# Reassigning which expert-output pair of each group is scaled on ScalarE and summed on GpSimd, and moving those steps in the schedule

A Trainium2 kernel in raw Bass, reviewed for correctness before it was run.

## The reference

~~~python
import numpy as np
import jax
import jax.numpy as jnp
def _softmax(x, axis=-1):
    return jax.nn.softmax(x, axis=axis)
def _gelu(x):
    return jax.nn.gelu(x, approximate=True)
def _silu(x):
    return jax.nn.silu(x)
def _sigmoid(x):
    return jax.nn.sigmoid(x)
def _layernorm(x, axis=-1, eps=1e-05):
    m = jnp.mean(x, axis=axis, keepdims=True)
    v = jnp.var(x, axis=axis, keepdims=True)
    return (x - m) / jnp.sqrt(v + eps)
def _scatter_add(tgt, idx, src, axis=0):
    return tgt.at[idx].add(src)
def _segment_sum(src, seg, n):
    return jax.ops.segment_sum(src, seg, n)
kernel_name = 'mk_flamingo_gated_d1_seqx_r8_f94d82'
def setup_inputs(seed: int=0):
    np.random.seed(seed)
    _w = jnp.asarray
    def _rec_inputs():
        import jax
        import jax.numpy as jnp
        _rk = jax.random.key(seed)
        x = 4.136e-05 + 0.9999 * jax.random.normal(jax.random.fold_in(_rk, 1), (64, 128, 128), jnp.float32)
        _lenS = 128 - jax.random.randint(jax.random.fold_in(_rk, 7), (64,), 0, max(1, 128 // 4) + 1, jnp.int32)
        _lenS2 = 77 - jax.random.randint(jax.random.fold_in(_rk, 8), (64,), 0, max(1, 77 // 4) + 1, jnp.int32)
        _ctx_1024P = jax.random.normal(jax.random.fold_in(_rk, 11), (64, 16, 128), jnp.float32)
        _ctx_1024c = jax.random.dirichlet(jax.random.fold_in(_rk, 511), 0.3 * jnp.ones((16,), jnp.float32), (64, 77))
        _ctx_1024t = jnp.einsum('bsk,bkd->bsd', _ctx_1024c, _ctx_1024P)
        _ctx_1024t = _ctx_1024t * jax.lax.rsqrt(jnp.mean(jnp.square(_ctx_1024t)) + 1e-12) * 0.953939
        ctx_1024 = -0.000125008 + 0.999885 * (_ctx_1024t + 0.3 * jax.random.normal(jax.random.fold_in(_rk, 611), (64, 77, 128), jnp.float32))
        _g = jax.random.normal(jax.random.fold_in(_rk, 9001), (2, 1), jnp.float32)
        _g = jnp.sign(_g) * jnp.maximum(jnp.abs(_g), 1.0) + (_g == 0) * 1.0
        g_xattn = _g[0]
        g_ffn = _g[1]
        return (x, ctx_1024, g_xattn, g_ffn)
    x, ctx_1024, g_xattn, g_ffn = _rec_inputs()
    def _L0_xattn_setup():
        import jax, jax.numpy as jnp
        import numpy as np
        EMB = 128
        key = jax.random.key(seed)
        k1, k2, k3, k4, k5 = jax.random.split(key, 5)
        batch = jax.random.normal(k1, (8, 512, EMB), dtype=jnp.float32)
        latent = jax.random.normal(k2, (8, 128, EMB), dtype=jnp.float32)
        s = 1.0 / np.sqrt(EMB)
        Wk = jax.random.normal(k3, (EMB, EMB), dtype=jnp.float32) * s
        Wq = jax.random.normal(k4, (EMB, EMB), dtype=jnp.float32) * s
        Wv = jax.random.normal(k5, (EMB, EMB), dtype=jnp.float32) * s
        return {'batch': batch, 'latent': latent, 'Wk': Wk, 'Wq': Wq, 'Wv': Wv}
    _L0_xattn_all = _L0_xattn_setup()
    _L0_xattn_in = {k: v for k, v in _L0_xattn_all.items() if k in ('Wk', 'Wq', 'Wv')}
    del _L0_xattn_all
    def _L0_ffn_setup():
        import jax, jax.numpy as jnp
        import numpy as np
        B, T, C, H, E, MIN_E = (4, 256, 128, 128, 16, 2)
        IS_CAUSAL = False
        def _forward(hidden_states, sim_matrix, gates, q_proj, k_proj, v_proj, o_proj):
            b, t, c = hidden_states.shape
            n = b * t
            x = hidden_states.reshape(n, c)
            xn = x / jnp.maximum(jnp.linalg.norm(x, axis=-1, keepdims=True), 1e-12)
            sn = sim_matrix / jnp.maximum(jnp.linalg.norm(sim_matrix, axis=0, keepdims=True), 1e-12)
            logits = xn @ sn - jax.nn.sigmoid(gates)
            gated = jax.nn.relu(logits)
            hard = (gated > 0).astype(gated.dtype)
            mask = gated + jax.lax.stop_gradient(hard - gated)
            inactive = jnp.sum(hard, axis=1) == 0
            _, fb_idx = jax.lax.top_k(logits, MIN_E)
            fb = jnp.zeros((n, logits.shape[1]), gated.dtype).at[jnp.arange(n)[:, None], fb_idx].set(1.0)
            put = jax.lax.stop_gradient(inactive[:, None].astype(gated.dtype) * fb)
            mask = mask * (1.0 - put) + put
            masked = jnp.where(mask > 0, gated, -jnp.inf)
            w = jax.nn.softmax(masked, axis=-1)
            def moe_proj(p):
                y = jnp.einsum('nc,ech->neh', x, p)
                return jnp.einsum('ne,neh->nh', w, y)
            q = moe_proj(q_proj).reshape(b, t, -1)
            k = moe_proj(k_proj).reshape(b, t, -1)
            v = moe_proj(v_proj).reshape(b, t, -1)
            h = q.shape[-1]
            scores = jnp.einsum('bth,bsh->bts', q, k) / jnp.sqrt(jnp.asarray(h, q.dtype))
            if IS_CAUSAL and t > 1:
                causal = jnp.tril(jnp.ones((t, t), bool))
                scores = jnp.where(causal[None], scores, -jnp.inf)
            attn = jax.nn.softmax(scores, axis=-1)
            o = jnp.einsum('bts,bsh->bth', attn, v).reshape(n, h)
            z = jnp.einsum('ne,nh->enh', w, o)
            out = jnp.einsum('enh,ehc->nc', z, o_proj)
            return out.reshape(b, t, c)
        key = jax.random.key(seed)
        ks = jax.random.split(key, 6)
        lim_qkv = float(np.sqrt(6.0 / (C + H)))
        inp = {'hidden_states': jax.random.normal(ks[0], (B, T, C), jnp.float32), 'sim_matrix': jax.random.normal(ks[1], (C, E), jnp.float32), 'gates': jnp.zeros((E,), jnp.float32), 'q_proj': jax.random.uniform(ks[2], (E, C, H), jnp.float32, -lim_qkv, lim_qkv), 'k_proj': jax.random.uniform(ks[3], (E, C, H), jnp.float32, -lim_qkv, lim_qkv), 'v_proj': jax.random.uniform(ks[4], (E, C, H), jnp.float32, -lim_qkv, lim_qkv), 'o_proj': jax.random.uniform(ks[5], (E, H, C), jnp.float32, -lim_qkv, lim_qkv)}
        return inp
    _L0_ffn_all = _L0_ffn_setup()
    _L0_ffn_in = {k: v for k, v in _L0_ffn_all.items() if k in ('sim_matrix', 'gates', 'q_proj', 'k_proj', 'v_proj', 'o_proj')}
    del _L0_ffn_all
    return {'x': x, 'ctx_1024': ctx_1024, 'g_xattn': g_xattn, 'g_ffn': g_ffn, 'L0_xattn_Wk': _L0_xattn_in['Wk'], 'L0_xattn_Wq': _L0_xattn_in['Wq'], 'L0_xattn_Wv': _L0_xattn_in['Wv'], 'L0_ffn_sim_matrix': _L0_ffn_in['sim_matrix'], 'L0_ffn_gates': _L0_ffn_in['gates'], 'L0_ffn_q_proj': _L0_ffn_in['q_proj'], 'L0_ffn_k_proj': _L0_ffn_in['k_proj'], 'L0_ffn_v_proj': _L0_ffn_in['v_proj'], 'L0_ffn_o_proj': _L0_ffn_in['o_proj']}
def reference(x, ctx_1024, g_xattn, g_ffn, L0_xattn_Wk, L0_xattn_Wq, L0_xattn_Wv, L0_ffn_sim_matrix, L0_ffn_gates, L0_ffn_q_proj, L0_ffn_k_proj, L0_ffn_v_proj, L0_ffn_o_proj):
    import jax
    import jax.numpy as jnp
    def _L0_xattn_ref(batch, latent, Wk, Wq, Wv):
        import jax, jax.numpy as jnp
        import numpy as np
        EMB = 128
        keys = jnp.einsum('bpe,fe->bpf', batch, Wk)
        queries = jnp.einsum('ble,fe->blf', latent, Wq)
        values = jnp.einsum('bpe,fe->bpf', batch, Wv)
        scale = 1.0 / jnp.sqrt(jnp.asarray(batch.shape[-1], dtype=batch.dtype))
        weights = jnp.einsum('ble,bpe->blp', queries, keys) * scale
        weights = jax.nn.softmax(weights, axis=-1)
        attention = jnp.einsum('blp,bpe->ble', weights, values)
        return attention
    def _L0_ffn_ref(hidden_states, sim_matrix, gates, q_proj, k_proj, v_proj, o_proj):
        import jax, jax.numpy as jnp
        import numpy as np
        B, T, C, H, E, MIN_E = (4, 256, 128, 128, 16, 2)
        IS_CAUSAL = False
        def _forward(hidden_states, sim_matrix, gates, q_proj, k_proj, v_proj, o_proj):
            b, t, c = hidden_states.shape
            n = b * t
            x = hidden_states.reshape(n, c)
            xn = x / jnp.maximum(jnp.linalg.norm(x, axis=-1, keepdims=True), 1e-12)
            sn = sim_matrix / jnp.maximum(jnp.linalg.norm(sim_matrix, axis=0, keepdims=True), 1e-12)
            logits = xn @ sn - jax.nn.sigmoid(gates)
            gated = jax.nn.relu(logits)
            hard = (gated > 0).astype(gated.dtype)
            mask = gated + jax.lax.stop_gradient(hard - gated)
            inactive = jnp.sum(hard, axis=1) == 0
            _, fb_idx = jax.lax.top_k(logits, MIN_E)
            fb = jnp.zeros((n, logits.shape[1]), gated.dtype).at[jnp.arange(n)[:, None], fb_idx].set(1.0)
            put = jax.lax.stop_gradient(inactive[:, None].astype(gated.dtype) * fb)
            mask = mask * (1.0 - put) + put
            masked = jnp.where(mask > 0, gated, -jnp.inf)
            w = jax.nn.softmax(masked, axis=-1)
            def moe_proj(p):
                y = jnp.einsum('nc,ech->neh', x, p)
                return jnp.einsum('ne,neh->nh', w, y)
            q = moe_proj(q_proj).reshape(b, t, -1)
            k = moe_proj(k_proj).reshape(b, t, -1)
            v = moe_proj(v_proj).reshape(b, t, -1)
            h = q.shape[-1]
            scores = jnp.einsum('bth,bsh->bts', q, k) / jnp.sqrt(jnp.asarray(h, q.dtype))
            if IS_CAUSAL and t > 1:
                causal = jnp.tril(jnp.ones((t, t), bool))
                scores = jnp.where(causal[None], scores, -jnp.inf)
            attn = jax.nn.softmax(scores, axis=-1)
            o = jnp.einsum('bts,bsh->bth', attn, v).reshape(n, h)
            z = jnp.einsum('ne,nh->enh', w, o)
            out = jnp.einsum('enh,ehc->nc', z, o_proj)
            return out.reshape(b, t, c)
        return _forward(hidden_states, sim_matrix, gates, q_proj, k_proj, v_proj, o_proj)
    x = x + jnp.tanh(g_xattn[0]) * _L0_xattn_ref(ctx_1024, _layernorm(x, axis=-1), L0_xattn_Wk, L0_xattn_Wq, L0_xattn_Wv)
    x = x + jnp.tanh(g_ffn[0]) * _L0_ffn_ref(_layernorm(x, axis=-1), L0_ffn_sim_matrix, L0_ffn_gates, L0_ffn_q_proj, L0_ffn_k_proj, L0_ffn_v_proj, L0_ffn_o_proj)
    return x
_drawn_inputs = setup_inputs
def setup_inputs(seed=0):
    import zlib
    import numpy as np
    out = dict(_drawn_inputs(seed))
    spreads = {'L0_ffn_gates': (0.0, 0.1)}
    factors = {}
    for name, (base, spread) in spreads.items():
        noise = np.random.default_rng([zlib.crc32(name.encode()), seed]).standard_normal(out[name].shape)
        drawn = base * np.exp(spread * noise) if base else spread * noise
        out[name] = jnp.asarray(drawn.astype(out[name].dtype))
    for name, factor in factors.items():
        out[name] = (out[name] * factor).astype(out[name].dtype)
    return out
~~~

## The kernel before

This version passed the check below.

Parts that the change does not touch are left out, as marked.

~~~python
from contextlib import ExitStack
import concourse.bass as bass
from concourse import mybir
ALU = mybir.AluOpType
ACT = mybir.ActivationFunctionType
F32 = mybir.dt.float32
F16 = mybir.dt.float16
U32 = mybir.dt.uint32
I32 = mybir.dt.int32
AX_X = mybir.AxisListType.X
P = 128
G = 4
Q, K, V, O = range(4)
EPS = 1e-5
X_UP = 4096.0
W_UP = 16384.0
W_SLOTS = 4
F_SLOTS = 4
Z_SLOTS = 8
G_SLOTS = 3
LEAD = 4
O_READY = 7
Y_FIRST = 8
GATE_STEPS = 12
EXP_AT = 8
QUAD = 4
PAIRS_Y = 8
Y_PAIRS = ((0, 0, True), (0, 2, True), (1, 0, True), (1, 2, False),
           (2, 0, True), (2, 2, True), (3, 0, True), (3, 2, False))
Y_PAIRS_LAST = ((0, 0, True), (0, 2, False), (1, 0, True), (1, 2, False),
                (2, 0, True), (3, 0, True), (2, 2, True), (3, 2, True))
ADDS = 2 * QUAD
def flamingo_gated_moe_attention(nc, x, ctx_in, g_xattn, g_ffn, Wk, Wq, Wv, sim_matrix, gates,
                                 q_proj, k_proj, v_proj, o_proj, out):
    B, T, C = x.shape
    _, S, _ = ctx_in.shape
    E = sim_matrix.shape[1]
    assert T == P and C == P and E == 16 and B % G == 0
    NG = B // G
    N = G * P
    X_LOADS = [0, G, 2 * G, B // 4, B // 2, 3 * B // 4, B]
    RSQRT_C = float(P) ** -0.5
    PAIRS = E // 2
    with ExitStack() as ctx:
        def sb(name, shape, dt=F32):
            return ctx.enter_context(nc.sbuf_tensor(name, shape, dt))
        def psum(name):
            return ctx.enter_context(nc.psum_tensor(name, [P, N], F32))
        def sem(name):
            return ctx.enter_context(nc.semaphore(name))
        x_all = sb("x_all", [P, B, C])
        ctx_g = sb("ctx_g", [S, G, C])
        w_hi = sb("w_hi", [P, 4, E, P], F16)
        w_lo = sb("w_lo", [P, 4, E, P], F16)
        stage = sb("stage", [P, 4, E, P])
        zq = sb("zq", [P, 2, Z_SLOTS, N], F16)
        zq_full = sb("zq_full", [P, F_SLOTS, N])
        wq_bc = sb("wq_bc", [P, W_SLOTS, 2, N])
        ident = sb("ident", [P, P])
        ones = sb("ones", [P, P])
        iota_i = sb("iota_i", [P, E], I32)
        iota_f = sb("iota_f", [P, E])
        minus_half = sb("minus_half", [P, G])
        plus_half = sb("plus_half", [P, E])
        gx = sb("gx", [P, 1])
        gf = sb("gf", [P, 1])
        tanh_x = sb("tanh_x", [P, 1])
        tanh_f = sb("tanh_f", [P, 1])
        exp_0 = sb("exp_0", [P, 1])
        gates_b = sb("gates_b", [P, E])
        sig = sb("sig", [P, E])
        sim_sb = sb("sim_sb", [P, E])
        sim_sq = sb("sim_sq", [P, E])
        sim_nrm = sb("sim_nrm", [P, E])
        sn = sb("sn", [P, E])
        wk_sb = sb("wk_sb", [P, P])
        wq_sb = sb("wq_sb", [P, P])
        wv_sb = sb("wv_sb", [P, P])
        m_kq = sb("m_kq", [P, P])
        wvT = sb("wvT", [P, P])
        wmax = sb("wmax", [P, 4])
        wmax_t = sb("wmax_t", [4, 1])
        wmax_d = sb("wmax_d", [4, 4])
        wmax_all = sb("wmax_all", [P, 4])
        w_pow = sb("w_pow", [P, 4])
        w_up = sb("w_up", [P, 4])
        score_scale = sb("score_scale", [P, 1])
        out_scale = sb("out_scale", [P, 1])
        bn1 = sb("bn1", [P, G, 6])
        mv1 = sb("mv1", [P, G, 2])
        rstd1 = sb("rstd1", [P, G])
        shift1 = sb("shift1", [P, G])
        xn = sb("xn", [P, G, C])
        xnT = sb("xnT", [P, N])
        ctxT = sb("ctxT", [P, G * S])
        kxT = sb("kxT", [P, G * S])
        nmax_x = sb("nmax_x", [P, G])
        px = sb("px", [P, G, S])
        sum_x = sb("sum_x", [P, G])
        rsum_x = sb("rsum_x", [P, G])
        pxT = sb("pxT", [S, N])
        vx = sb("vx", [S, N])
        bn2 = sb("bn2", [P, G, 6])
        mv2 = sb("mv2", [P, G, 2])
        rstd2 = sb("rstd2", [P, G])
        shift2 = sb("shift2", [P, G])
        norm2 = sb("norm2", [P, G])
        rnorm2 = sb("rnorm2", [P, G])
# ... lines 109 to 124 left out
        w_rows = nc.dram_tensor("w_rows", [NG, E * G, P], F32, kind="Internal").ap()
# ... lines 126 to 226 left out
        def cap(groups):
            return min(groups, NG)
        def has(g):
            return 0 <= g < NG
        def passes(eng, body):
            for i in range(-2, NG + 2):
                body(i)
        def zq_at(i, s):
            g, e = (i, s + LEAD) if s < E - LEAD else (i + 1, s - E + LEAD)
            return [(g, e)] if has(g) else []
        END_Y_BANKS = ((y0, oT_p), (m0, m1), (acc[Q], acc[K]), (acc[V], x2T_p))
        def end_fill(g, p):
            return g == NG - 2 and p >= PAIRS_Y // 2
        def y_banks(g, p):
            if g == NG - 1:
                return END_Y_BANKS[p % 4]
            return END_Y_BANKS[2 + p % 2] if end_fill(g, p) else END_Y_BANKS[0]
        def y_pairs(g):
            return Y_PAIRS_LAST if g == NG - 1 else Y_PAIRS
        def y_at(i, s):
            if s % 2 == 1 or i >= NG:
                return []
            g, p = (i - 1, (s - Y_FIRST) // 2) if s >= Y_FIRST else (i - 2, (s + E - Y_FIRST) // 2)
# ... lines 250 to 283 left out
        HIGH_AT = [(-1, 2), (-1, 4), (-1, 8), (0, 1)]
        LOW_AT = [(-1, 7), (-1, 9), (-1, 10), (0, 3)]
        @block.sync
        def _(sp):
# ... lines 288 to 322 left out
            def body(i):
                g1, g2, gc, gd = i + 2, i + 1, i - 1, i - 2
                for s in range(E):
                    if s in (2, 4):
                        spread_q(i, PAIRS - 2 + s // 4)
                    if s == 7 and has(g1 + 1):
                        load_context(g1 + 1)
                    if s == 9 and has(g2):
                        weight_rows(g2)
                        for j in range(3):
                            spread_q(g2, j)
                    if s == 12:
                        spread_q(g2, 3)
                    if s == 11 and has(gd):
                        store(gd)
                    if s == 14:
                        spread_q(g2, 4)
                    if s == 15:
                        spread_q(g2, 5)
            passes(sp, body)
            sp.wait_ge(out_stored, 16 * NG)
        @block.gpsimd
        def _(pool):
            nc.gpsimd.memset(ident[:], 0.0).then_inc(pool_set, 1)
            nc.gpsimd.memset(ones[:], 1.0)
            nc.gpsimd.memset(w_new[:], 0.0)
            nc.gpsimd.memset(minus_half[:], -0.5)
            nc.gpsimd.memset(plus_half[:], 0.5)
            nc.gpsimd.iota(iota_i[:], pattern=[[1, E]], base=0, channel_multiplier=0).then_inc(pool_set, 1)
            pool.wait_ge(pool_set, 2)
            nc.gpsimd.affine_select(out=ident[:], in_=ident[:], compare_op=ALU.not_equal, fill=1.0, base=0,
                                    pattern=[[-1, P]], channel_multiplier=1).then_inc(consts, 1)
            def setup_norms():
                pool.wait_ge(prep_dve, 3)
                nc.gpsimd.tensor_tensor(sim_nrm[:], sim_sq[:], plus_half[:], ALU.pow).then_inc(nrm_root, 1)
            def first_rstd(g):
                wait(pool, bn1_done, 2 * g + 2)
                wait(pool, xn_done, g)
                nc.gpsimd.tensor_scalar(shift1[:], mv1[:, :, 0], -1.0, None, ALU.mult)
                nc.gpsimd.tensor_scalar(rstd1[:], mv1[:, :, 1], EPS, None, ALU.add).then_inc(rstd1_step, 1)
                wait(pool, rstd1_step, 3 * g + 1)
                nc.gpsimd.tensor_tensor(rstd1[:], rstd1[:], minus_half[:], ALU.pow).then_inc(rstd1_step, 1)
                wait(pool, rstd1_step, 3 * g + 2)
                nc.gpsimd.tensor_tensor(shift1[:], shift1[:], rstd1[:], ALU.mult).then_inc(rstd1_step, 1)
            def second_rstd(g):
                wait(pool, bn2_done, 2 * g + 2)
                wait(pool, x2_done, g)
                nc.gpsimd.tensor_scalar(shift2[:], mv2[:, :, 0], -1.0, None, ALU.mult)
                nc.gpsimd.tensor_scalar(rstd2[:], mv2[:, :, 1], EPS, None, ALU.add).then_inc(rstd2_step, 1)
                wait(pool, rstd2_step, 3 * g + 1)
                nc.gpsimd.tensor_tensor(rstd2[:], rstd2[:], minus_half[:], ALU.pow).then_inc(rstd2_step, 1)
                wait(pool, rstd2_step, 3 * g + 2)
                nc.gpsimd.tensor_tensor(shift2[:], shift2[:], rstd2[:], ALU.mult).then_inc(rstd2_step, 1)
            def second_norm(g):
                wait(pool, rnorm_done, g)
                nc.gpsimd.tensor_scalar(norm2[:], mv2[:, :, 1], float(C), None, ALU.mult).then_inc(norm_step, 1)
                wait(pool, norm_step, 3 * g + 1)
                nc.gpsimd.tensor_tensor(norm2[:], norm2[:], plus_half[:, 0:G], ALU.pow).then_inc(norm_step, 1)
                wait(pool, norm_step, 3 * g + 2)
                nc.gpsimd.tensor_tensor(norm2[:], norm2[:], rstd2[:], ALU.mult).then_inc(norm_step, 1)
            def zq_low(g, e):
                wait(pool, zq_hi_done, E * g + e + 1)
                nc.gpsimd.tensor_tensor(zq[:, 1, e % Z_SLOTS, :], zq_full[:, e % F_SLOTS, :],
                                        zq[:, 0, e % Z_SLOTS, :], ALU.subtract).then_inc(zq_lo_pool, 1)
            def y_pool_add(g, p):
                k, b0, _ = y_pairs(g)[p]
                n = pool_pairs(g, p)
                wait(pool, y_scaled, n + 1)
                wait_y_summed(pool, g, p)
                for j in range(QUAD):
                    for b in range(2):
                        wait(pool, y_pool_added, ADDS * n + 2 * j + b - 1)
                        nc.gpsimd.tensor_tensor(rows(x_all, g, b0 + b), y_sc[:, n % 2, b, j, :],
                                                rows(x_all, g, b0 + b), ALU.add).then_inc(y_pool_added, 1)
            def body(i):
                g1, g2, gc, gd = i + 2, i + 1, i - 1, i - 2
                if i == -2:
                    first_rstd(0)
                    setup_norms()
                for s in range(E):
                    if s == 0 and has(g2):
                        second_rstd(g2)
                    if s == 0 and has(gd) and i <= NG:
                        y_pool_add(gd, 3)
                    for g, e in zq_at(i, s):
                        zq_low(g, e)
                    if s == 1 and has(g2):
                        second_norm(g2)
                    if s == 11 and has(g1 + 1):
                        first_rstd(g1 + 1)
                    if s == 8 and has(gd) and i <= NG:
                        y_pool_add(gd, 7)
                    if i == NG and s == 12:
                        y_pool_add(gc, 1)
                        y_pool_add(gc, 3)
            passes(pool, body)
        @block.scalar
        def _(act):
            act.dma_start(gx[:], g_xattn.partition_broadcast(P)).then_inc(small_in, 16)
            act.dma_start(gf[:], g_ffn.partition_broadcast(P)).then_inc(small_in, 16)
            act.dma_start(gates_b[:], gates.partition_broadcast(P)).then_inc(small_in, 16)
            act.dma_start(wv_sb[:], Wv).then_inc(small_in, 16)
            act.dma_start(sim_sb[:], sim_matrix).then_inc(small_in, 16)
            act.wait_ge(small_in, 16 * 5)
            nc.scalar.activation(sig[:], gates_b[:], ACT.Sigmoid)
            nc.scalar.activation(tanh_x[:], gx[:], ACT.Tanh)
            nc.scalar.activation(tanh_f[:], gf[:], ACT.Tanh).then_inc(tanh_done, 1)
            act.wait_ge(tanh_done, 1)
            nc.scalar.activation(exp_0[:], tanh_f[:], ACT.Exp)
            act.wait_ge(prep_pe, 2)
            nc.scalar.activation(m_kq[:], acc[Q][:, 0:P], ACT.Copy).then_inc(m_kq_done, 1)
            nc.scalar.activation(wvT[:], acc[K][:, 0:P], ACT.Copy, scale=tanh_x[:]).then_inc(wvT_done, 1)
            def weight_high(m):
                act.wait_ge(prep_dve, 5)
                nc.scalar.activation(w_hi[:, m], stage[:, m], ACT.Copy, scale=w_up[:, m:m + 1]).then_inc(hi_done, 1)
            def zq_high(g, e):
                wait(act, zq_full_done, E * g + e + 1)
                wait_used(act, *before(g, e, Z_SLOTS), zq_used, acc_ps[V])
                nc.scalar.activation(zq[:, 0, e % Z_SLOTS, :], zq_full[:, e % F_SLOTS, :],
                                     ACT.Copy).then_inc(zq_hi_done, 1)
            def y_scale(g, p):
                k, b0, _ = y_pairs(g)[p]
                n = pool_pairs(g, p)
                wait(act, w_out_done, 2 * g + 2)
                wait(act, y_ps, PAIRS_Y * g + p + 1)
                wait(act, y_pool_added, ADDS * (n - 1))
                for b, bank in enumerate(y_banks(g, p)):
                    for j in range(QUAD):
                        e = QUAD * k + j
                        last = nc.scalar.activation(y_sc[:, n % 2, b, j, :], bank[:, tok(j)], ACT.Copy,
                                                    scale=w_out[:, g % 2, e, b0 + b:b0 + b + 1])
                last.then_inc(y_scaled, 1)
            def body(i):
                g1, g2, gc, gd = i + 2, i + 1, i - 1, i - 2
                for s in range(E):
                    if s == E - 1 and has(i):
                        wait(act, cscore_ps, i)
                        wait(act, v_tok_ps, i)
                        for m, dst in enumerate((qT, kT, vT)):
                            wait(act, acc_ps[m], i + 1)
                            nc.scalar.activation(dst[:], acc[m][:], ACT.Copy,
                                                 scale=1.0 / (X_UP * W_UP)).then_inc(acc_sb[m], 1)
                    for g, e in zq_at(i, s):
                        zq_high(g, e)
                    if s == 0 and has(gc):
                        wait(act, v_tok_ps, gc + 1)
                        wait(act, oT_ps, gc)
                        nc.scalar.activation(v_sb[:].rearrange("p b h -> p (b h)"), m0[:],
                                             ACT.Copy).then_inc(v_tok_sb, 1)
                    if s == 1 and has(g2):
                        wait(act, rstd2_step, 3 * g2 + 3)
                        wait(act, x2T_ps, g2)
                        for b in range(G):
                            last = nc.scalar.activation(x2[:, b, :], rows(x_all, g2, b), ACT.Identity,
                                                        bias=shift2[:, b:b + 1], scale=rstd2[:, b:b + 1])
                        last.then_inc(x2_done, 1)
                    if s == 2 and has(g2):
                        wait(act, x2T_ps, g2 + 1)
                        wait(act, x2T_moved, g2)
                        wait(act, logit_ps, g2)
                        nc.scalar.activation(x2T[:], m0[:], ACT.Copy, scale=X_UP).then_inc(x2T_sb, 1)
                    if s == 2 and has(gc):
                        wait(act, cmax_done, 2 * gc + 2)
                        wait(act, cpT_ps, gc)
                        wait(act, rsum_c_done, gc)
                        for b in range(G):
                            last = nc.scalar.activation(pc[:, b, :], m1[:, tok(b)], ACT.Exp,
                                                        bias=nmax_c[:, b:b + 1], scale=score_scale[:],
                                                        accum_out=sum_c[:, b:b + 1])
                        last.then_inc(cexp_done, 1)
                    if s == 3 and has(g1):
                        wait(act, rstd1_step, 3 * g1 + 3)
                        wait(act, xnT_ps, g1)
                        for b in range(G):
                            last = nc.scalar.activation(xn[:, b, :], rows(x_all, g1, b), ACT.Identity,
                                                        bias=shift1[:, b:b + 1], scale=rstd1[:, b:b + 1])
                        last.then_inc(xn_done, 1)
                    if s == 4 and has(gc):
                        wait(act, cpT_ps, gc + 1)
                        wait(act, oT_ps, gc)
                        nc.scalar.activation(pcT[:], m1[:], ACT.Copy).then_inc(cpT_sb, 1)
                    if s == 5 and has(g1):
                        wait(act, xnT_ps, g1 + 1)
                        wait(act, xscore_ps, g1)
                        nc.scalar.activation(xnT[:], m0[:], ACT.Copy).then_inc(xnT_sb, 1)
                    if s == 5 and has(g2):
                        wait(act, gate_arg_done, g2 + 1)
                        nc.scalar.activation(gate_e[:], gate_arg[:], ACT.Exp).then_inc(gate_exp, 1)
                    if s == 6 and has(g1):
                        wait(act, ctxT_ps, g1 + 1)
                        wait(act, vx_ps, g1)
                        nc.scalar.activation(ctxT[:], m1[:, 0:G * S], ACT.Copy).then_inc(ctxT_sb, 1)
                    if s == 7 and has(g1):
                        wait(act, kxT_ps, g1 + 1)
                        wait(act, xscore_ps, g1)
                        nc.scalar.activation(kxT[:], m1[:, 0:G * S], ACT.Copy, scale=RSQRT_C).then_inc(kxT_sb, 1)
                    if s == Y_FIRST and has(gc):
                        wait(act, oT_ps, gc + 1)
                        wait(act, y_ps, PAIRS_Y * (gc - 1))
                        nc.scalar.activation(oT[:, gc % 2, 0, :], oT_p[:], ACT.Copy).then_inc(oT_hi_done, 1)
                    if s == 8 and has(g2):
                        wait(act, wT_ps, g2 + 1)
                        wait(act, w_rows_in, 16 * g2)
                        nc.scalar.activation(wT[:], m0[0:E * G, 0:P], ACT.Copy).then_inc(wT_sb, 1)
                    if s == 10 and has(g1):
                        wait(act, xmax_done, g1 + 1)
                        wait(act, pxT_ps, g1)
                        wait(act, rsum_x_done, g1)
                        for b in range(G):
                            last = nc.scalar.activation(px[:, b, :], m1[:, b * S:(b + 1) * S], ACT.Exp,
                                                        bias=nmax_x[:, b:b + 1],
                                                        accum_out=sum_x[:, b:b + 1])
                        last.then_inc(xexp_done, 1)
                    if s == 10 and has(g1):
                        wait(act, vx_ps, g1 + 1)
                        wait(act, att_ps, g1)
                        nc.scalar.activation(vx[:], m0[0:S, :], ACT.Copy).then_inc(vx_sb, 1)
                    if s == 11 and has(g2):
                        wait(act, x2T_sb, g2 + 1)
                        wait(act, zq_full_done, E * g2)
                        nc.scalar.activation(x2T_p[:], x2T[:], ACT.Copy).then_inc(x2T_moved, 1)
                    if s == 12 and has(g1):
                        wait(act, pxT_ps, g1 + 1)
                        wait(act, att_ps, g1)
                        nc.scalar.activation(pxT[:], m1[0:S, :], ACT.Copy).then_inc(pxT_sb, 1)
                    if (i, s) in HIGH_AT:
                        weight_high(HIGH_AT.index((i, s)))
                    if s == 14 and has(gc) and i < NG:
                        y_scale(gc, 3)
                    if s == 6 and has(gd) and i < NG:
                        y_scale(gd, 7)
                    if i == NG and s == 9:
                        y_scale(gd, 7)
                    if i == NG and s == 12:
                        y_scale(gc, 1)
                        y_scale(gc, 3)
            passes(act, body)
        @block.vector
        def _(dve):
            def stats(g, src, bn, mv, done):
                for b in range(G):
                    last = nc.vector.bn_stats(bn[:, b, :], rows(src, g, b))
                last.then_inc(done, 1)
                wait(dve, done, 2 * g + 1)
                for b in range(G):
                    last = nc.vector.bn_aggr(mv[:, b, :], bn[:, b, :])
                last.then_inc(done, 1)
            def setup():
                dve.wait_ge(small_in, 16 * 5)
                nc.vector.tensor_tensor(sim_sq[:], sim_sb[:], sim_sb[:], ALU.mult).then_inc(prep_dve, 1)
                dve.wait_ge(consts, 1)
                nc.vector.tensor_copy(iota_f[:], iota_i[:]).then_inc(prep_dve, 1)
                dve.wait_ge(prep_pe, 3)
                nc.vector.tensor_copy(sim_sq[:], acc[V][:, 0:E]).then_inc(prep_dve, 1)
            def weight_max(m):
                dve.wait_ge(proj_in[m], 16)
                nc.vector.tensor_reduce(wmax[:, m:m + 1], stage[:, m].rearrange("p e h -> p (e h)"), AX_X,
                                        ALU.max, apply_absolute_value=True).then_inc(wmax_done, 1)
            def setup_weights():
                dve.wait_ge(nrm_root, 1)
                step = prep_chain
                nc.vector.tensor_scalar(sim_nrm[:], sim_nrm[:], 1e-12, None, ALU.max).then_inc(step, 1)
                dve.wait_ge(step, 1)
                nc.vector.reciprocal(sim_nrm[:], sim_nrm[:]).then_inc(step, 1)
                dve.wait_ge(step, 2)
                nc.vector.tensor_tensor(sn[:], sim_sb[:], sim_nrm[:], ALU.mult).then_inc(prep_dve, 1)
                dve.wait_ge(wmax_ps, 1)
                nc.vector.tensor_reduce(wmax_t[:], acc[V][0:4, 0:P], AX_X, ALU.max).then_inc(step, 1)
                dve.wait_ge(step, 3)
                nc.vector.tensor_scalar(wmax_d[:], ident[0:4, 0:4], wmax_t[:], None, ALU.mult).then_inc(step, 1)
                dve.wait_ge(wmax_ps, 2)
                nc.vector.tensor_scalar(wmax_all[:], acc[K][:, 0:4], 2.0 ** -60, 2.0 ** 60, ALU.max,
                                        ALU.min).then_inc(step, 1)
                dve.wait_ge(step, 5)
                nc.vector.tensor_scalar(w_pow[:].bitcast(U32), wmax_all[:].bitcast(U32), 0x7F800000, None,
                                        ALU.bitwise_and).then_inc(step, 1)
                dve.wait_ge(step, 6)
                nc.vector.reciprocal(w_up[:], w_pow[:]).then_inc(step, 1)
                nc.vector.tensor_scalar(score_scale[:], w_pow[:, Q:Q + 1], w_pow[:, K:K + 1], RSQRT_C,
                                        ALU.mult, ALU.mult)
                nc.vector.tensor_scalar(out_scale[:], w_pow[:, V:V + 1], w_pow[:, O:O + 1], 1.0 / W_UP,
                                        ALU.mult, ALU.mult).then_inc(step, 1)
                dve.wait_ge(step, 8)
                nc.vector.tensor_scalar(w_up[:], w_up[:], W_UP, None, ALU.mult).then_inc(prep_dve, 1)
                dve.wait_ge(tanh_done, 1)
                nc.vector.tensor_scalar(out_scale[:], out_scale[:], tanh_f[:], None, ALU.mult).then_inc(prep_dve, 1)
            def weight_low(m):
                dve.wait_ge(hi_done, m + 1)
                nc.vector.scalar_tensor_tensor(
                    out=w_lo[:, m].rearrange("p e h -> p (e h)"), in0=stage[:, m].rearrange("p e h -> p (e h)"),
                    scalar=w_up[:, m:m + 1], in1=w_hi[:, m].rearrange("p e h -> p (e h)"),
                    op0=ALU.mult, op1=ALU.subtract).then_inc(lo_done, 1)
            def gate_logits(g):
                def link(ins, n):
                    ins.then_inc(gate_step, 1)
                    dve.wait_ge(gate_step, GATE_STEPS * g + n)
                wait(dve, rnorm_inv, g + 1)
                wait(dve, logit_ps, g + 1)
                lg = m0[:, 0:G * E].rearrange("p (b e) -> p b e", e=E)
                nc.vector.tensor_tensor(logit[:], lg, rnorm2[:].unsqueeze(2).broadcast_to([P, G, E]),
                                        ALU.mult).then_inc(logit_read, 1)
                wait(dve, logit_read, g + 1)
                link(nc.vector.tensor_tensor(logit[:], logit[:], sig[:].unsqueeze(1).broadcast_to([P, G, E]),
                                             ALU.subtract), 1)
                for b in range(G):
                    last = nc.vector.max(top[:, b, :], logit[:, b, :])
                last.then_inc(gate_step, 1)
            def gate_mask(g):
                def link(ins, n):
# ... lines 632 to 703 left out
            def body(i):
                g1, g2, gc, gd = i + 2, i + 1, i - 1, i - 2
                first, second = i == -2, i == -1
                if first:
# ... lines 708 to 710 left out
                for s in range(E):
# ... lines 712 to 716 left out
                    if s == 1 and has(gc):
                        wait(dve, cscore_ps, gc + 1)
                        wait(dve, cexp_done, gc)
                        nc.vector.tensor_reduce(nmax_c[:], m1[:].rearrange("p (b t) -> p b t", b=G), AX_X,
                                                ALU.max, negate=True).then_inc(cmax_done, 1)
                        wait(dve, cmax_done, 2 * gc + 1)
                        nc.vector.tensor_scalar(nmax_c[:], nmax_c[:], score_scale[:], None,
# ... lines 724 to 739 left out
                    if s == 9 and has(g1):
                        wait(dve, xscore_ps, g1 + 1)
                        wait(dve, xexp_done, g1)
                        nc.vector.tensor_reduce(nmax_x[:], m1[:, 0:G * S].rearrange("p (b t) -> p b t", b=G),
                                                AX_X, ALU.max, negate=True).then_inc(xmax_done, 1)
                    if s == 9 and first:
                        weight_max(K)
# ... lines 747 to 751 left out
                    if s == 11 and first:
                        weight_max(V)
                    if s == O_READY and has(gc) and i < NG:
                        out_weights(gc)
                    if s == Y_FIRST and has(gc):
# ... lines 757 to 773 left out
                    if (i, s) in LOW_AT:
                        weight_low(LOW_AT.index((i, s)))
                    if i == NG and s == 2:
                        y_add(gd, 4)
                    if i == NG and s == 3:
                        out_weights(gc)
                        y_add(gd, 5)
                    if i == NG and s == Y_FIRST:
                        y_add(gd, 6)
                        for p in (0, 2, 4, 5, 6, 7):
                            y_add(gc, p)
            passes(dve, body)
        @block.tensor
        def _(pe):
            pe.wait_ge(kq_in, 16 * 2)
            nc.tensor.matmul(acc[Q][:, 0:P], wk_sb[:], wq_sb[:], start=True, stop=True).then_inc(prep_pe, 1)
            pe.wait_ge(consts, 1)
            pe.wait_ge(small_in, 16 * 5)
            nc.tensor.transpose(acc[K][:, 0:P], wv_sb[:], ident[:]).then_inc(prep_pe, 1)
            pe.wait_ge(prep_dve, 1)
            nc.tensor.matmul(acc[V][:, 0:E], ones[:], sim_sq[:], start=True, stop=True).then_inc(prep_pe, 1)
            def share_weight_max():
                pe.wait_ge(wmax_done, 4)
# ... lines 797 to 799 left out
                pe.wait_ge(wvT_done, 1)
                nc.tensor.matmul(acc[K][:, 0:4], ones[0:4, :], wmax_d[:], start=True, stop=True).then_inc(wmax_ps, 1)
            def experts(i, s):
                if i == 0 and s == 0:
# ... lines 804 to 825 left out
            def y_pair(g, p):
                if p == 0:
# ... lines 828 to 830 left out
                    pe.wait_ge(oT_lo_done, g + 1)
                if g == NG - 1:
                    if p == 0:
                        wait_y_read(pe, NG - 2, 3)
                    elif p < 4:
                        wait_y_read(pe, NG - 2, p + 4)
                    else:
                        wait_y_read(pe, g, p - 4)
# ... lines 839 to 843 left out
                elif p < 6:
                    for m in ((Q, K), (V,))[p % 2]:
                        wait(pe, acc_sb[m], NG)
                    wait(pe, zq_full_done, E * NG)
                else:
                    wait_y_read(pe, g, p - 2)
# ... lines 850 to 853 left out
            SMALL_AT = [(Q, 1), (K, 0), (K, 2), (V, 1)]
            def small_product(i, s, b):
                g1, g2 = i + 2, i + 1
                if s == 4 and has(g2):
# ... lines 858 to 861 left out
                    last = nc.tensor.matmul(m0[:, b * E:(b + 1) * E], x2T[:, tok(b)], sn[:],
                                            start=True, stop=True)
                    if b == G - 1:
                        last.then_inc(logit_ps, 1)
                if s == 9 and has(g1):
# ... lines 867 to 869 left out
                    last = nc.tensor.matmul(m1[:, b * S:(b + 1) * S], xnT[:, tok(b)],
                                            kxT[:, b * S:(b + 1) * S], start=True, stop=True)
                    if b == G - 1:
                        last.then_inc(xscore_ps, 1)
            def scores(g, i):
                wait(pe, acc_sb[K], g + 1)
                wait(pe, x1_done, cap(i + 2))
                for b in range(G):
                    done = nc.tensor.matmul(m1[:, tok(b)], qT[:, tok(b)], kT[:, tok(b)], start=True, stop=True)
                done.then_inc(cscore_ps, 1)
            def body(i):
                g1, g2, gc, gd = i + 2, i + 1, i - 1, i - 2
                if i == -1:
                    share_weight_max()
                for s in range(E):
                    if has(i):
                        experts(i, s)
                    else:
                        for b in range(G):
                            small_product(i, s, b)
                    end = i == NG
                    if s == 0 and end:
                        scores(gc, i)
# ... lines 893 to 898 left out
                    if end and s < 2:
                        y_pair(gd, PAIRS_Y // 2 + s)
                    if s == 1 and has(gc) and not end:
                        scores(gc, i)
# ... lines 903 to 927 left out
                    if s == 7 and has(g1):
                        if i == -2:
                            pe.wait_ge(m_kq_done, 1)
                        wait(pe, ctxT_sb, g1 + 1)
                        nc.tensor.matmul(m1[:, 0:G * S], m_kq[:], ctxT[:], start=True, stop=True).then_inc(kxT_ps, 1)
                    if s == O_READY and has(gc):
                        wait(pe, v_tok_sb, gc + 1)
                        wait(pe, cpT_sb, gc + 1)
                        if gc > 0:
                            wait_y_read(pe, gd, 3 if end else PAIRS_Y - 1)
                        for b in range(G):
                            last = nc.tensor.matmul(oT_p[:, tok(b)], v_sb[:, b, :], pcT[:, tok(b)],
                                                    start=True, stop=True)
                        last.then_inc(oT_ps, 1)
                    if end and s in (8, 9):
                        y_pair(gd, PAIRS_Y - 10 + s)
                    if end and s == 12:
                        for p in range(PAIRS_Y):
# ... lines 946 to 951 left out
                    if s == 10 and has(g1):
# ... lines 953 to 956 left out
                        for b in range(G):
                            last = nc.tensor.matmul(m0[0:S, tok(b)], ctxT[:, b * S:(b + 1) * S], wvT[:],
                                                    start=True, stop=True)
                        last.then_inc(vx_ps, 1)
                    if s == 12 and has(g1):
# ... lines 962 to 965 left out
                    if s == 14 and has(g1):
                        wait(pe, pxT_sb, g1 + 1)
                        wait(pe, vx_sb, g1 + 1)
                        for b in range(G):
                            last = nc.tensor.matmul(m1[:, tok(b)], pxT[:, tok(b)], vx[:, tok(b)],
                                                    start=True, stop=True)
                        last.then_inc(att_ps, 1)
                    for g, p in y_at(i, s):
                        y_pair(g, p)
            passes(pe, body)
_INS = ['x', 'ctx_1024', 'g_xattn', 'g_ffn', 'L0_xattn_Wk', 'L0_xattn_Wq', 'L0_xattn_Wv', 'L0_ffn_sim_matrix',
        'L0_ffn_gates', 'L0_ffn_q_proj', 'L0_ffn_k_proj', 'L0_ffn_v_proj', 'L0_ffn_o_proj']
def kernel(**inputs):
# ... lines 979 to 981 left out
    from concourse.bass_utils import run_bass_kernel_spmd as _run
    nc = _bacc.Bacc("TRN2", target_bir_lowering=False, num_devices=1)
    arrays, args = {}, []
    for name in _INS:
        a = _np.ascontiguousarray(inputs[name])
        arrays[f"in_{name}_dram"] = a
        args.append(nc.dram_tensor(f"in_{name}_dram", a.shape, _mybir.dt.from_np(a.dtype), kind="ExternalInput").ap())
    out = nc.dram_tensor("out_dram", arrays["in_x_dram"].shape, _mybir.dt.float32, kind="ExternalOutput").ap()
# ... lines 990 to 993 left out
~~~

## The change

For each group, two of the eight expert-output pairs bypass VectorE: ScalarE scales them from PSUM into `y_sc`, and GpSimd adds them into `x_all`. The change makes pair 2 the first of these instead of pair 3, so ScalarE scales it at step 12 and GpSimd sums it at step 14 of the same trip. GpSimd's pair work also moves behind the `zq_low`, norm and rstd work of a step, so that the matmul operands are not delayed. Pair 3 goes to VectorE.

~~~diff
--- before.py
+++ after.py
@@ -24,9 +24,9 @@
 GATE_STEPS = 12
 EXP_AT = 8
 QUAD = 4
 PAIRS_Y = 8
-Y_PAIRS = ((0, 0, True), (0, 2, True), (1, 0, True), (1, 2, False),
+Y_PAIRS = ((0, 0, True), (0, 2, True), (1, 0, False), (1, 2, True),
            (2, 0, True), (2, 2, True), (3, 0, True), (3, 2, False))
 Y_PAIRS_LAST = ((0, 0, True), (0, 2, False), (1, 0, True), (1, 2, False),
                 (2, 0, True), (3, 0, True), (2, 2, True), (3, 2, True))
 ADDS = 2 * QUAD
@@ -401,16 +401,18 @@
                     setup_norms()
                 for s in range(E):
                     if s == 0 and has(g2):
                         second_rstd(g2)
-                    if s == 0 and has(gd) and i <= NG:
-                        y_pool_add(gd, 3)
                     for g, e in zq_at(i, s):
                         zq_low(g, e)
                     if s == 1 and has(g2):
                         second_norm(g2)
                     if s == 11 and has(g1 + 1):
                         first_rstd(g1 + 1)
+                    if s == 0 and has(gd):
+                        y_pool_add(gd, 3)
+                    if s == 14 and has(gc) and i < NG:
+                        y_pool_add(gc, 2)
                     if s == 8 and has(gd) and i <= NG:
                         y_pool_add(gd, 7)
                     if i == NG and s == 12:
                         y_pool_add(gc, 1)
@@ -546,10 +548,10 @@
                         wait(act, att_ps, g1)
                         nc.scalar.activation(pxT[:], m1[0:S, :], ACT.Copy).then_inc(pxT_sb, 1)
                     if (i, s) in HIGH_AT:
                         weight_high(HIGH_AT.index((i, s)))
-                    if s == 14 and has(gc) and i < NG:
-                        y_scale(gc, 3)
+                    if s == 12 and has(gc) and i < NG:
+                        y_scale(gc, 2)
                     if s == 6 and has(gd) and i < NG:
                         y_scale(gd, 7)
                     if i == NG and s == 9:
                         y_scale(gd, 7)
~~~

## The check

The check is the build for the chip, then a run in the instruction-level simulator with its race detector on. The run must end, and the outputs must be finite and agree with the reference within bounds. The ways it can end:

A. it passes
B. a data race: two accesses to the same memory (SBUF, PSUM or DRAM) that nothing orders, a PSUM bank conflict among them
C. a semaphore race: a wait that different increments can meet, or an increment or clear that is not ordered with a wait and can change what the wait sees
D. deadlock or hang: instructions wait on each other for ever, whether the build finds the cycle, the simulator stops, or the run times out
E. NaN or inf turns up in an output or on the way
F. wrong values: finite, but they differ from the reference by more than the check allows
G. a read of memory that was never written or still holds another tile's data, or an access out of bounds
H. the build refuses the kernel: no space, an operand or instruction that the hardware rules do not allow, or a check of the builder such as low-precision accumulation
I. the chip stops the program with an error

## The review, before the run

**Roles after the change.** In `Y_PAIRS` the third field is False where ScalarE scales and GpSimd adds. `Y_PAIRS_LAST` confirms this: its False entries, 1 and 3, are the pairs GpSimd adds at `i == NG`. For ordinary groups the False pairs are now 2 and 7. With B = 64 and G = 4, NG is 16.

**Producers of `y_scaled`.** For an ordinary group g, ScalarE calls `y_scale(gc, 2)` at trip g+1, s = 12. It calls `y_scale(gd, 7)` at trip g+2, s = 6, or at s = 9 when that trip is NG. That is two increments per group, and nothing scales pair 3.

**Consumers of `y_scaled`.** GpSimd now has three calls per ordinary group:
- `y_pool_add(gc, 2)` at trip g+1, s = 14.
- `y_pool_add(gd, 3)` at trip g+2, s = 0. It was kept, although pair 3 is no longer a GpSimd pair.
- `y_pool_add(gd, 7)` at s = 8.

`y_pool_add` has no guard on the pair's flag, so the middle call emits real waits and adds. This is the place that deserves the least trust.

**Worked with g = 0.** The body of `pool_pairs` is not shown. Its uses, `y_sc[:, n % 2]` and `wait(pool, y_scaled, n + 1)`, fit a count of earlier False pairs.
- Pair 2 has n = 0 and waits for `y_scaled` ≥ 1. ScalarE supplies this at trip 1, s = 12.
- Pair 3 has n = 1, because pair 2 now precedes it. At trip 2, s = 0 GpSimd waits for `y_scaled` ≥ 2. Only `y_scale(0, 7)` can raise it, at ScalarE trip 2, s = 6.

**Can ScalarE reach s = 6 with GpSimd parked at s = 0?**
- At s = 5 ScalarE runs `wait(act, gate_arg_done, g2 + 1)` with g2 = 3. The gate path on VectorE starts with `wait(dve, rnorm_inv, g + 1)`. That follows `norm2`, which GpSimd's `second_norm(g2)` writes at s = 1, behind the parked call.
- Independently, `y_scale(0, 7)` needs `y_ps` ≥ 8. TensorE issues pair 7 at s = 6, after its experts 5 and 6. At s = 0, `zq_at(2, 0)` gives expert 4, so GpSimd has written low halves only through expert 4. `zq_low(2, 5)` comes at s = 1. TensorE stops before pair 7.

Both chains close a cycle: GpSimd waits for ScalarE, and ScalarE waits for work behind GpSimd's wait. Program order on each queue leaves no way round. The Trainium skill's page Debugging Trainium Hangs lists an unsatisfiable set of semaphore waits as a cause of hangs, and this is one.

**A second doubt on the same line.** The guard `i <= NG` was dropped. At i = NG+1, gd = NG−1 and `y_pool_add(NG - 1, 3)` would be emitted again after its call at `i == NG`, s = 12. That would add the pair twice, but execution never gets there.

**Checked and found safe.**
- `y_sc` slots: pair 2 uses slot 0 and pair 7 slot 1. ScalarE's `wait(act, y_pool_added, ADDS * (n - 1))` protects reuse.
- Pair 2's timing: PE issues it at s = 12, its weights come from `out_weights` at s = 7, and GpSimd adds it at s = 14. No cycle there.
- `second_rstd(g2)` still precedes the stalled call, so ScalarE's wait at s = 1 is met.
- `x_all` rows: pair 2 follows pair 0 through `wait_y_summed`. Its body is not shown, but it takes the pair as an argument.
- Shapes, dtypes and scale factors are unchanged.

**Remaining uncertainty.** VectorE's ordinary `y_add` schedule is hidden. If it is fixed by pair number rather than by flag, ScalarE and VectorE could both read pair 2's banks earlier. If `pool_pairs` were hard-coded, the extra call could add stale `y_sc` data instead of waiting.

Chances: A 2%, B 5%, C 2%, D 85%, E 0%, F 3%, G 1%, H 2%, I 0%.

Forecast: D

## The result

The version deadlocked.

~~~text
DeadlockException: Deadlock detected!
simulate(): machine quiescent with 25 timeline(s) still parked — deadlock:
  core 0 I-127: parked on SemWait { wait: SyncWait { sync_type: semaphore, id: 132, ant_name: Some("ctxT_ps"), wait_mode: sem_ge_imm, wait_value: Some(5), wait_reg: None }, receive_overhead_ns: 0 }
  core 0 I-2532: parked on SemWait { wait: SyncWait { sync_type: semaphore, id: 168, ant_name: Some("zq_full_done"), wait_mode: sem_ge_imm, wait_value: Some(41), wait_reg: None }, receive_overhead_ns: 4 }
  core 0 I-4941: parked on SemWait { wait: SyncWait { sync_type: semaphore, id: 148, ant_name: Some("norm_step"), wait_mode: sem_ge_imm, wait_value: Some(12), wait_reg: None }, receive_overhead_ns: 7 }
  core 0 I-4943: parked on DeviceAcquire { device: Engine { engine: DVE, component: WAIT_STAGE }, role: OTHER, parts: DeviceParts { mask: 65535, mode: 0 } }
  core 0 I-4945: parked on DeviceAcquire { device: Engine { engine: DVE, component: WAIT_STAGE }, role: OTHER, parts: DeviceParts { mask: 65535, mode: 0 } }
  core 0 I-637: parked on SemWait { wait: SyncWait { sync_type: semaphore, id: 192, ant_name: Some("y_scaled"), wait_mode: sem_ge_imm, wait_value: Some(2), wait_reg: None }, receive_overhead_ns: 8 }
  core 0 I-9080: parked on DeviceAcquire { device: Engine { engine: PE, component: WAIT_STAGE }, role: OTHER, parts: DeviceParts { mask: 65535, mode: 0 } }
  core 0 I-9080: parked on SemWait { wait: SyncWait { sync_type: semaphore, id: 170, ant_name: Some("zq_lo_pool"), wait_mode: sem_ge_imm, wait_value: Some(38), wait_reg: None }, receive_overhead_ns: 29 }
  core 0 I-9081: parked on DeviceAcquire { device: Engine { engine: PE, component: WAIT_STAGE }, role: OTHER, parts: DeviceParts { mask: 65535, mode: 0 } }
  core 0 I-9082: parked on DeviceAcquire { device: Engine { engine: PE, component: WAIT_STAGE }, role: OTHER, parts: DeviceParts { mask: 65535, mode: 0 } }
  core 0 I-9083: parked on DeviceAcquire { device: Engine { engine: PE, component: WAIT_STAGE }, role: OTHER, parts: DeviceParts { mask: 65535, mode: 0 } }
  core 0 I-9084: parked on DeviceAcquire { device: Engine { engine: PE, component: WAIT_STAGE }, role: OTHER, parts: DeviceParts { mask: 65535, mode: 0 } }
  core 0 I-9085: parked on DeviceAcquire { device: Engine { engine: PE, component: WAIT_STAGE }, role: OTHER, parts: DeviceParts { mask: 65535, mode: 0 } }
  core 0 I-9086: parked on DeviceAcquire { device: Engine { engine: PE, component: WAIT_STAGE }, role: OTHER, parts: DeviceParts { mask: 65535, mode: 0 } }
[cut]
~~~

## The repair

A later version passed the same check. Against the failing version:

~~~diff
--- before.py
+++ after.py
@@ -402,20 +402,18 @@
                 for s in range(E):
                     if s == 0 and has(g2):
                         second_rstd(g2)
                     for g, e in zq_at(i, s):
                         zq_low(g, e)
                     if s == 1 and has(g2):
                         second_norm(g2)
                     if s == 11 and has(g1 + 1):
                         first_rstd(g1 + 1)
-                    if s == 0 and has(gd):
-                        y_pool_add(gd, 3)
                     if s == 14 and has(gc) and i < NG:
                         y_pool_add(gc, 2)
                     if s == 8 and has(gd) and i <= NG:
                         y_pool_add(gd, 7)
                     if i == NG and s == 12:
                         y_pool_add(gc, 1)
                         y_pool_add(gc, 3)
             passes(pool, body)
         @block.scalar
~~~

## Why

**The fault.** The change makes pair 2 the first ScalarE/GpSimd pair of an ordinary group, in place of pair 3. On ScalarE, `y_scale(gc, 3)` became `y_scale(gc, 2)`. On GpSimd, `y_pool_add(gc, 2)` was added at s = 14, but the old call stayed; it was moved behind `zq_low` and lost its `i <= NG` guard:

`if s == 0 and has(gd):`
`y_pool_add(gd, 3)`

An ordinary group now has two `y_scale` calls that raise `y_scaled` and three `y_pool_add` calls that wait for it.

**Which wait stopped.** The log shows `y_scaled` with `wait_value: Some(2)`. In the printed code only `y_pool_add` waits on that semaphore. The other parked waits place it:

- `zq_lo_pool` ≥ 38 is 16·2 + 6, so `zq_low(2, 5)` has not been posted. `zq_at` puts that at trip i = 2, s = 1.
- `norm_step` ≥ 12 is 3·3 + 3, the end of `second_norm(3)`, also on trip 2 at s = 1.

So GpSimd stopped before those calls at s = 1 of trip 2. The last pair call before that point is `y_pool_add(0, 3)` at s = 0. The wait is `n + 1`, so `pool_pairs` gave pair 3 the number 1.

**The cycle, in code order on trip 2.**

1. GpSimd, s = 0: after `zq_low(2, 4)` it stops in `y_pool_add(0, 3)`. `y_scaled` is 1, from `y_scale(0, 2)` at trip 1, s = 12.
2. The next increment is `y_scale(0, 7)` on ScalarE, at s = 6.
3. ScalarE stops earlier. `zq_full_done` ≥ 41 is 16·2 + 8 + 1, the wait of `zq_high(2, 8)` at s = 4.
4. VectorE is held at `norm_step` ≥ 12: I-4943 and I-4945 queue for the DVE wait stage behind I-4941. The line that makes `zq_full` is left out; if VectorE makes it, expert 8 lies behind this wait.
5. `norm_step` 12 comes from `second_norm(3)`, behind GpSimd's stopped call.

A second cycle confirms it. TensorE waits for `zq_lo_pool` ≥ 38, which also lies behind GpSimd's call. `y_at(2, 6)` gives pair 7 of group 0, and `y_scale(0, 7)` needs that pair's `y_ps`.

The `ctxT_ps` ≥ 5 wait fits a later context load held up by the same stop. Its code is left out.

**The repair.** It deletes exactly those two lines, and the later version passed. Each call to `y_scale` on an ordinary group then has one matching `y_pool_add`. This is a cure: pair 3 is flagged True in the new `Y_PAIRS` and has no scaled data for GpSimd to add.

Everything else in the change survives in the passing version: the new `Y_PAIRS`, `y_scale(gc, 2)` at s = 12, `y_pool_add(gc, 2)` at s = 14, and the pair calls placed after `zq_low`. None of these caused the stop.

The deletion also removes a second defect. Without `i <= NG`, trip NG + 1 would have called `y_pool_add(NG - 1, 3)` again, after its call at `i == NG`. That trip was never reached. Restoring only the guard would not help, since trip 2 satisfies it (not run).

**Not settled.** The body of `pool_pairs` and the maker of `zq_full` are left out, and the log is cut. What the extra call would have added, had it gone on, is not run.

## On a chip

The same waits in the same queue order would leave GpSimd and ScalarE stopped on a chip, so the kernel would very likely hang until the execution timeout. This rests on the code and on the Trainium skill's page Debugging Trainium Hangs, which lists an unsatisfiable set of semaphore waits as a cause; no chip run is shown.

## The review in hindsight

The review was right, and the deciding step was to count `y_scaled` producers against consumers after the `Y_PAIRS` edit. It saw that `y_pool_add` has no test of the pair's flag, and it worked trip 2 out: "at trip 2, s = 0 GpSimd waits for `y_scaled` ≥ 2". The log shows that value. Its TensorE chain, with `zq_low(2, 5)` stuck behind the call, matches `zq_lo_pool` ≥ 38. Its VectorE chain through `norm2` matches `norm_step` ≥ 12.

One detail differs. The review had ScalarE held at s = 5 by `wait(act, gate_arg_done, g2 + 1)`. The run holds it one step earlier, on `zq_full_done` ≥ 41 in `zq_high(2, 8)` at s = 4. The printed `zq_at` places that call there, though whether VectorE would have supplied expert 8 first depends on lines left out. The conclusion is unaffected, because both places come before `y_scale(0, 7)` at s = 6.

## What to carry to other kernels

When work moves from one item to another in a hand-synchronised pipeline, list every call that raises the hand-off semaphore and every call that waits on it, per group, and match each wait with the increment that meets it. A leftover consumer does not have to wait for something that never comes: here the increment existed, but later in the schedule and behind work queued after the stopped wait. Place the waiter and the next increment in code order on their own queues, then ask what the incrementing engine needs from the stopped one.
